# A change to a kernel

A Trainium2 kernel in raw Bass for eight cores. Each change is traced through the code before it is run; then its result is given, and at the end why.

## The inputs

From the reference program:

~~~python
kernel_name = 'mk_vit_tower_d1_tok_img256_r4_ca8fe8'
~~~

The reference program's inputs, by name, type and shape, before any split over the cores:

~~~text
x: float32 [16, 1, 224, 224]
L0_tok_W: float32 [64, 64]
L0_tok_b: float32 [64]
L0_attn_Wk: float32 [64, 64]
L0_attn_Wq: float32 [64, 64]
L0_attn_Wv: float32 [64, 64]
L0_attn_Wlr: float32 [64, 1]
L0_attn_blr: float32 [1]
L0_attn_Ws: float32 [2, 64, 64]
L0_attn_bs: float32 [2, 64]
L0_ffn_ln1_w: float32 [64]
L0_ffn_ln2_w: float32 [64]
L0_ffn_wq: float32 [64, 64]
L0_ffn_wk: float32 [32, 64]
L0_ffn_wv: float32 [32, 64]
L0_ffn_wo: float32 [64, 64]
L0_ffn_router_w: float32 [8, 64]
L0_ffn_w1: float32 [8, 170, 64]
L0_ffn_w2: float32 [8, 64, 170]
L0_ffn_w3: float32 [8, 170, 64]
~~~

## The kernel

This version passes the check below. Parts that the changes do not touch are left out, as marked.

~~~python
from contextlib import ExitStack
import numpy as np
import concourse.bass as bass
from concourse import mybir
F32 = mybir.dt.float32
F32R = mybir.dt.float32r
BF16 = mybir.dt.bfloat16
ALU = mybir.AluOpType
ACT = mybir.ActivationFunctionType
AX = mybir.AxisListType
IMAGES = 16
CORES = 8
OWN = IMAGES // CORES
# ... lines 14 to 17 left out
D = 64
# ... lines 19 to 26 left out
PAIR_W = 2 * MAIN + TAIL_W
CHUNKS = [(0, 4), (4, 7)]
HALF = IMAGES * TOK // 2
WIDE = 512
GROUP_W = [WIDE] * (HALF // WIDE) + [HALF % WIDE]
GROUPS = len(GROUP_W)
GROUP_AT = [sum(GROUP_W[:g]) for g in range(GROUPS)]
CHUNK = 128
BANK = 512
def key_chunks(qt):
    keys, n = (qt + 1) * TP, -(-(qt + 1) * TP // BANK)
# ... lines 38 to 44 left out
C_ID = 0
# ... lines 46 to 59 left out
C_ALL = C_RANK + NT * NE
F_TOK, F_KV, F_W1, F_W1T, F_KT, F_COLS = 0, D, 3 * D, 4 * D, 5 * D, 7 * D
F_BTOK, F_B0, F_B1, F_BLR, F_WLR = range(F_COLS, F_COLS + 5)
F_ALL = F_COLS + 5
def shape_constants():
    c = np.zeros((128, C_ALL), np.float32)
    c[:, C_ID:C_ID + 128] = np.eye(128)
    c[:TP, C_MASK:C_MASK + TP] = np.triu(np.full((TP, TP), NEG), 1)
    for out in range(3):
        for r in range(128):
            part, d = (r % 64) // 16, r % 16
            src = (out * 2 + r // 64) * HD + d
            low = part % 2 if out < 2 else part // 2
# ... lines 73 to 99 left out
class Steps:
    def __init__(self, eng, sem):
        self.eng, self.sem, self.start, self.n, self.base = eng, sem, 0, 0, 0
    def round(self, i, per, done=0):
        self.n, self.base = done, self.start + i * per
    def link(self, ins):
        self.n += 1
        ins.then_inc(self.sem, 1)
        self.eng.wait_ge(self.sem, self.base + self.n)
def vit_block(nc, A):
    ctx = ExitStack()
    with ctx:
# ... lines 112 to 115 left out
        con = sb("con", [128, C_ALL])
# ... lines 117 to 121 left out
        ident = con[:, C_ID:C_ID + 128]
# ... lines 123 to 156 left out
        st2 = sb("st2", [TP, 8, NT])
        kx = each("kx", [Q_ROWS, NKV, TOK], F32R)
        v1 = each("v1", [TP, NT, NKV, 32])
        mx = each("mx", [TP, NT, 32])
        mx2 = each("mx2", [TP, NT - 4, NH])
        wts = each("wts", [40, TOK], F32R)
        rt = sb("rt", [TP, 8, NT, NE])
        wt = sb("wt", [TP, NT, 40])
        first_room = ExitStack()
        def first(name, shape):
# ... lines 167 to 174 stand in the diff
        x1f = first("x1f", [128, HALF])
        eps_ln = first("eps_ln", [128, 1])
        hsq, logv, rs1 = [[wide(f"{n}_{k}") for k in range(2)] for n in ("hsq", "logv", "rs1")]
        error, dz2f, dsum, dz1f = [wide(n) for n in ("error", "dz2f", "dsum", "dz1f")]
        si2, t2, u2 = [wide(n) for n in ("si2", "t2", "u2")]
        alr_rows = first("alr_rows", [128, 2 * HALF // CHUNK])
        si1, t1, y1 = [[wide(f"{n}_{k}") for k in range(2)] for n in ("si1", "t1", "y1")]
        prod1, sum1 = wide("prod1"), wide("sum1")
        xs_rows = [first(f"xs_rows{k}", [128, 2 * WIDE // CHUNK, 2 * D]) for k in range(2)]
        dz_rows = first("dz_rows", [128, 2 * WIDE // CHUNK, 2 * D])
        mraw = first("mraw", [128, 2 * PAIRS * PAIR_W])
        own_mid = [first(f"own_mid{i}", rows) for i in range(OWN)]
        own_sq = [first(f"own_sq{i}", rows) for i in range(OWN)]
# ... lines 188 to 217 left out
        P = ctx.enter_context(nc.psum_tensor("P", [128, 8, BANK], F32))
        B_GRAD, B_VAR, B_Z1, B_KMV, B_Z2, B_DA, B_DZ2, B_XS = range(8)
# ... lines 220 to 223 left out
        def tok_cols(c):
            t0, t1 = CHUNKS[c]
            return slice(t0 * TP, t1 * TP)
        def width(c):
            return (CHUNKS[c][1] - CHUNKS[c][0]) * TP
        def in_turn(order, **stages):
            for name in order:
                next(stages[name], None)
            for stage in stages.values():
# ... lines 233 to 242 left out
        signals = {
            "loaded": "each of FIRST_LOADS has landed",
            "own_in": "the patch weights and this core's own patches have landed",
            **{f"patch_in{k}": f"sync: part {k} of all images' patches has landed" for k in range(PATCH_LOADS)},
            "later_loaded": "each of LATER_LOADS has landed",
            "pool_set": "Pool: one memset done (Pool's own order)",
            "first_set": "Pool: the memsets that the first stage reads are done",
            "set_done": "Pool: the remaining memsets are done",
            "dve_steps": "DVE: one step of a chain of dependent DVE instructions done",
            "bias_ps": "PE: mean of the patch bias",
            "fold_w_ps": "PE: both layers' weights folded with the key projection",
            "less0_ps": "PE: Wk with feature 0's row taken off the others",
            "centre_ready": "DVE: centred patch weights and bias",
            "fw_ready": "DVE: the folded first-pass weights",
            "masks_ready": "DVE: selection, identity and causal mask copies",
            "high_parts": "ACT: high part of weight block n (SPLIT)",
            "weights_split": "DVE: low part of weight block n (SPLIT)",
            "hc_ps": "PE: centred tokens of group g",
            "hsq_ready": "ACT: their squares",
            "var_ps": "PE: variance of each token, on every feature's row",
            "log_ready": "ACT: ln(variance + eps)",
            "rs1_ready": "ACT: 1 / standard deviation",
            "x1f_ready": "DVE: normalised tokens, over the group's patches",
            "own_ps": "PE: own image's tokens, token-major",
            "own_saved": "ACT: the same in SBUF",
            "own_var": "DVE: their variance",
            "own_rstd": "Pool: their 1 / standard deviation",
            "own_ready": "DVE: own image's normalised tokens",
# ... lines 271 to 283 stand in the diff
            "dsum_ready": "DVE: the same with the skip path's part",
            "pool_steps": "Pool: one step of layer 1's slope",
            "slope1_ready": "Pool: layer 1's slope",
            "dz1_ready": "DVE: layer 1's gradient, feature-major",
            "xs_turned": "PE: tokens (odd counts), silu of layer 1 (even counts) turned to rows",
            "xs_saved": "ACT: those rows in SBUF",
            "alr_ready": "ACT: tanh of the learning-rate logits",
            "dz_turned": "PE: a layer's gradient turned to rows",
            "dz_saved": "DVE: those rows times the learning rate",
            "grad_ps": "PE: group g added to the weight gradients",
            "gsum_ready": "DVE: gradient sums in SBUF",
            "gfold_ps": "PE: weight and bias gradients",
            "nws_ready": "DVE: updated weights and biases",
            "wz_ps": "PE: Wq times layer 1's new weights",
            "wz_pair_ready": "DVE: the same, block diagonal for two images",
            "w1_pair_ready": "DVE: layer 2's new weights, block diagonal",
            "query_ps": "PE: queries",
            "recall1_ps": "PE: layer 1's pre-activation",
            "recall_silu1": "ACT: its silu",
            "a1_ready": "DVE: layer 1's output",
            "recall2_ps": "PE: layer 2's pre-activation",
            "recall_silu2": "ACT: its silu",
            "recalled": "DVE: layer 2's output",
            "recalled_ps": "PE: the same turned to token rows",
            "qx_zero": "Pool: rows below the queries zeroed, then the normalised inputs x2",
            "smax_ps": "PE: one block of masked scores",
            "smax_read": "DVE: its row maximum",
            "max_ready": "DVE: all row maxima of an image",
            "mxt_ps": "PE: a chunk's maxima as rows",
            "mrow_act": "ACT: one head's maxima row, chunk 0",
            "mrow_dve": "DVE: one head's maxima row, chunk 1",
            "st_ps": "PE: two heads' shifted scores, keys on partitions",
            "exp_done": "ACT: their exponentials",
            "diag_done": "Pool: future keys of a diagonal block zeroed",
            "pv_ps": "PE: a piece's weighted values and sums",
            "pv_saved": "ACT: a chunk of them in SBUF",
            "den_ps": "PE: each head's sum on all its rows",
            "den_log": "ACT: ln of the sum",
            "rden_ready": "ACT: 1 / sum",
            "yn_ready": "DVE: attention output of a chunk",
            "wo_ps": "PE: output projection",
            "wo_used": "DVE: the residual sum",
            "var_post": "DVE: its mean square + eps",
            "rstd_post": "Pool: its 1 / root mean square",
            "rest_ready": "DVE: all residual terms but the experts",
            "post_steps": "DVE: one step of the chain in after()",
            "route_steps": "DVE: one step of the chain in route()",
            "xd2_ready": "DVE: the experts' input, each token twice",
            "xd2_ps": "PE: the same turned to features",
            "xmh_ready": "ACT: its high part",
            "xm_ready": "DVE: high | low parts",
            "logit_ps": "PE: router logits",
            "logit_read": "DVE: logits less their maximum",
            "exp_r": "ACT: their exponentials",
            "wt_ready": "DVE: the experts' weights by token",
            "wt_ps": "PE: the same turned to rows",
            "wth_ready": "ACT: their high part",
            "wts_ready": "DVE: high | low parts",
            "h1_ps": "PE: w1 products of a block",
            "silu_done": "ACT: their silu",
            "h3_ps": "PE: w3 products of a block",
            "hh_ready": "DVE: silu times w3 products",
            "bw_ps": "PE: a pair's routing weights on its rows",
            "bw_saved": "ACT: the same in SBUF",
            "y_ps": "PE: w2 products of a pair",
            "z_ready": "DVE: w2 products times routing weights",
            "z_added": "Pool: pairs summed so far (4 a chunk)",
            "fold_ps": "PE: both experts of each pair summed, token rows",
            "out_ready": "DVE: a chunk of the output",
            "out_sent": "sync: a chunk's DMA done",
        }
        S = {name: sem(name) for name in signals}
        in_memory = {
            "pre_steps": "DVE: one step of the chain in memory()",
            "xc_ready": "DVE: centred tokens",
# ... lines 359 to 361 left out
            "rstd_pre": "ACT: 1 / standard deviation, with and without the RMS norm's part",
            "xd_ready": "DVE: the attention's input, each token twice",
        }
        SM = [{name: sem(f"{name}_{i}") for name in in_memory} for i in range(OWN)]
        in_prepare = {
            "xd_ps": "PE: the same turned to features",
            "xh_ready": "ACT: its high part",
            "xs_ready": "DVE: high | low parts",
            "qk_ps": "PE: queries and keys of a chunk, then values",
            "rope_read": "DVE: a chunk's two products with cos and sin",
            "rope_done": "DVE: their sum",
            "qkh_ready": "ACT: its high part",
            "qkl_ready": "DVE: its low part",
            "v_high": "ACT: a key head's values, product of the high parts",
            "v_saved": "DVE: the values",
            "spread0_ps": "PE: chunk 0 of two heads' rows",
            "spread1_ps": "PE: chunk 1 of two heads' rows",
            "rows0_ready": "chunk 0 of those rows in SBUF",
            "rows1_ready": "chunk 1 of those rows in SBUF",
# ... lines 381 to 395 left out
        def spread_rows(eng, copy, i, o, c):
            dst, first, b = kx[i] if o == 2 else qx[i], 0 if o == 2 else 2 * o, spread_bank(i, o) + c
# ... lines 398 to 405 left out
        for k in range(2 * PAIRS):
            part = slice(k * PAIR_W, (k + 1) * PAIR_W)
# ... lines 408 to 415 left out
        def _(sp):
            for dst, src in FIRST_LOADS:
                sp.dma_start(dst, src).then_inc(S["loaded"], 16)
            for k in range(PATCH_LOADS):
                a, b = load_columns(k)
                sp.dma_start(x1f[:, a:b], A["patches"][:, a:b]).then_inc(S[f"patch_in{k}"], 16)
# ... lines 422 to 432 left out
        def _(pool):
# ... lines 434 to 452 left out
            def slope1(g):
                w, k = GROUP_W[g], g % 2
                pool.wait_ge(S["t1_ready"], g + 1)
                nc.gpsimd.tensor_tensor(prod1[:, 0:w], t1[k][:, 0:w], si1[k][:, 0:w],
                                        ALU.mult).then_inc(S["pool_steps"], 1)
                nc.gpsimd.tensor_tensor(sum1[:, 0:w], t1[k][:, 0:w], si1[k][:, 0:w],
                                        ALU.add).then_inc(S["pool_steps"], 1)
                pool.wait_ge(S["pool_steps"], 2 * g + 2)
                nc.gpsimd.tensor_tensor(y1[k][:, 0:w], sum1[:, 0:w], prod1[:, 0:w],
                                        ALU.subtract).then_inc(S["slope1_ready"], 1)
# ... lines 463 to 473 left out
            def prepare(i):
                if i:
# ... lines 476 to 480 left out
                    for k in range(OWN):
                        scale = st[k][:, 3, :].unsqueeze(2).broadcast_to(rows)
                        nc.gpsimd.tensor_tensor(x2[k][:], xc[k][:], scale, ALU.mult).then_inc(S["qx_zero"], 1)
# ... lines 484 to 489 left out
            def scores(i):
                for n, (kb, q0, q1) in enumerate(PIECES):
# ... lines 492 to 512 left out
            def experts(j):
                for n in range(27):
                    if n % 3 == 2 and n > 2:
# ... lines 516 to 526 left out
                        ins = nc.gpsimd.tensor_tensor(zacc[:, cols], before, zz[:, g % 2, 0:w], ALU.add)
                        ins.then_inc(S["z_added"], 2 if p == 1 else 1)
# ... lines 529 to 532 left out
        def _(pe):
            mm = nc.tensor.matmul
            def transposes(src, rows, b, ready):
                for c, (t0, t1) in enumerate(CHUNKS):
                    for t in range(t0, t1):
                        last = nc.tensor.transpose(P[0:rows, b + c, (t - t0) * TP:(t - t0 + 1) * TP],
                                                   src(t), ident[0:TP, 0:TP])
# ... lines 540 to 542 left out
            mm(P[:, 4, 0:1], con[:, C_MEAN:C_MEAN + 128], fraw[:, F_BTOK:F_BTOK + 1],
               start=True, stop=True).then_inc(S["bias_ps"], 1)
            for l in range(2):
                last = mm(P[:, 5, l * D:(l + 1) * D], fraw[0:D, F_KT:F_KT + 2 * D], ws[0:D, l, 0:D], start=True, stop=True)
            last.then_inc(S["fold_w_ps"], 1)
            mm(P[0:D, 6, 0:D], con[0:D, C_LESS0:C_LESS0 + D], fraw[0:D, F_KV:F_KV + D],
               start=True, stop=True).then_inc(S["less0_ps"], 1)
            def tiled(b, lhs, rhs, ready):
                for t in range(NT):
                    last = mm(P[0:TP, b, t * D:(t + 1) * D], lhs(t), rhs, start=True, stop=True)
# ... lines 553 to 558 left out
            def product(bank, weights, moving, g, first=True, last=True):
                return mm(P[:, bank, 0:GROUP_W[g]], weights, moving, start=first, stop=last)
            def centred(g):
# ... lines 562 to 564 left out
                if g >= 4:
                    pe.wait_ge(S["x1f_ready"], g - 3)
                product(g % 4, w_tok, x1f[:, cols_of(g)], g).then_inc(S["hc_ps"], 1)
            def variances(g):
                pe.wait_ge(S["hsq_ready"], g + 1)
                if OWN_FROM + 2 <= g < OWN_FROM + 2 + OWN:
                    pe.wait_ge(S["own_saved"], g - OWN_FROM - 1)
                if g >= 4:
                    pe.wait_ge(S["log_ready"], g - 3)
                product(4 + g % 4, con[:, C_MEAN:C_MEAN + 128], hsq[g % 2][:, 0:GROUP_W[g]], g).then_inc(S["var_ps"], 1)
            pe.wait_ge(S["centre_ready"], 1)
            centred(0)
            for g in range(GROUPS):
                if g + 1 < GROUPS:
                    centred(g + 1)
                if g == 0:
                    pe.wait_ge(S["fw_ready"], 1)
# ... lines 582 to 587 stand in the diff
                                               src[:, j * CHUNK:(j + 1) * CHUNK], ident)
                last.then_inc(S[turned_back], 1)
            def gradient(g):
                pe.wait_ge(S["dz_saved"], 2 * g + 2)
                pe.wait_ge(S["xs_saved"], 2 * g + 2)
                n = 2 * GROUP_W[g] // CHUNK
                for t in range(n):
                    last = mm(P[:, B_GRAD, 0:2 * D], xs_rows[g % 2][:, t, :], dz_rows[:, t, :],
                              start=g == 0 and t == 0, stop=g == GROUPS - 1 and t == n - 1)
                last.then_inc(S["grad_ps"], 1)
            def x1_to_rows(g):
                x = x1f[:, cols_of(g)]
                for j in range(GROUP_W[g] // CHUNK):
                    last = mm(P[:, B_XS, j * CHUNK:(j + 1) * CHUNK], x[:, j * CHUNK:(j + 1) * CHUNK], w_turn,
                              start=True, stop=True)
# ... lines 603 to 652 stand in the diff
                    pe.wait_ge(S["xs_saved"], 2 * g + 1)
                    to_rows(si1[g % 2], g, B_XS, "xs_turned")
            pe.wait_ge(S["gsum_ready"], 1)
            mm(P[:, B_DA, 0:D], wk_less0[0:D, :], gsum[0:D, 0:D], start=True, stop=True)
            mm(P[:, B_DA + 1, 0:D], wk_less0[:], gsum[:, D:2 * D], start=True, stop=True)
            for l in range(2):
                for half in range(2):
                    last = mm(P[half * D:(half + 1) * D, B_DZ1, l:l + 1], gsum[0:1, l * D:(l + 1) * D], ident[0:1, 0:1],
                              start=True, stop=True)
            last.then_inc(S["gfold_ps"], 1)
            pe.wait_ge(S["later_loaded"], 16 * len(LATER_LOADS))
            for c in range(2):
                mm(P[:, QUERY_BANK[c], 0:width(c)], wq_pair[:], xt[:, tok_cols(c)], start=True,
                   stop=True).then_inc(S["query_ps"], 1)
            pe.wait_ge(S["nws_ready"], 1)
            mm(P[:, 0, 0:D], wq_t[:], nws[0:D, 0, 0:D], start=True, stop=True).then_inc(S["wz_ps"], 1)
            weights_split = S["weights_split"]
            def recall():
                pe.wait_ge(S["wz_pair_ready"], 1)
                for c in range(2):
                    mm(P[:, 4 + c, 0:width(c)], wz_pair[:], xt[:, tok_cols(c)], start=True, stop=True).then_inc(S["recall1_ps"], 1)
                pe.wait_ge(S["w1_pair_ready"], 1)
                for c in range(2):
                    pe.wait_ge(S["a1_ready"], c + 1)
                    mm(P[:, 6 + c, 0:width(c)], w1_pair[:], recall_t[:, tok_cols(c)], start=True,
                       stop=True).then_inc(S["recall2_ps"], 1)
                for c, (t0, t1) in enumerate(CHUNKS):
                    pe.wait_ge(S["recalled"], c + 1)
                    for t in range(t0, t1):
                        last = nc.tensor.transpose(P[0:TP, 4 + c, (t - t0) * 128:(t - t0 + 1) * 128],
                                                   recall_t[:, t * TP:(t + 1) * TP], ident)
# ... lines 684 to 689 left out
            def prepare(i):
# ... lines 691 to 697 left out
                for c in range(2):
                    pe.wait_ge(S["xs_ready"], c + 1)
                    for k in range(2):
                        for w in (wah, wal):
                            last = mm(P[0:QK, qk_bank(i, c) + k, 0:width(c)], w[:, k * QK:(k + 1) * QK],
# ... lines 703 to 706 left out
                for t in range(NT):
                    last = mm(P[0:TP, b + 2, t * 2 * NV:(t + 1) * 2 * NV], xs[i][:, t * TP:(t + 1) * TP], wv[:],
# ... lines 709 to 711 left out
                for o in range(3):
                    for c in range(2):
# ... lines 714 to 720 left out
                        bank = spread_bank(i, o) + c
                        mm(P[:, bank, 0:width(c)], sel[0:QK, o, :], qkh[i][:, tok_cols(c)], start=True, stop=False)
                        mm(P[:, bank, 0:width(c)], sel[0:QK, 3 + o, :], qkl[i][:, tok_cols(c)], start=False,
                           stop=True).then_inc(S[f"spread{c}_ps"], 1)
                    yield
            def maxima(i):
# ... lines 727 to 731 left out
                for qt in range(NT):
                    for h in range(NH):
                        for k0, k1 in key_chunks(qt):
# ... lines 735 to 739 left out
                            last = mm(flat[0:TP, o + k0:o + k0 + wide], qx[i][:, h, qt * TP:(qt + 1) * TP],
                                      kx[i][:, h // 2, k0:k0 + wide], start=True, stop=diag >= k1)
                            if diag < k1:
                                last = mm(flat[0:TP, o + diag:o + k1], idb[:],
# ... lines 744 to 758 left out
            def scores(i):
                if i:
                    pe.wait_ge(S["exp_done"], 22)
                def weights(n):
                    kb, q0, q1 = PIECES[n]
                    for hp in range(2):
                        m = 2 * n + hp
                        if n == 0:
                            pe.wait_ge(S["mrow_act"], 4 * i + 2 * hp + 2)
                            pe.wait_ge(S["mrow_dve"], 4 * i + 2 * hp + 2)
                        if m >= 2:
                            pe.wait_ge(S["exp_done"], 22 * i + m - 1)
                        for j in range(2):
                            first_q = min(q0, q1 - LEAST)
                            last = mm(P[0:TP, (m % 2) * 2 + j, 0:q1 - first_q], kx[i][:, hp, kb * TP:(kb + 1) * TP],
                                      qx[i][:, 2 * hp + j, first_q:q1], start=True, stop=True)
                        last.then_inc(S["st_ps"], 1)
                def values(n):
# ... lines 777 to 827 left out
            def experts(j):
                def up(n):
                    c, p, k = n // 12, n // 3 % 4, n % 3
                    m = TAIL_W if k == 2 else MAIN
                    for b, ready, freed in ((2, "h1_ps", "silu_done"), (4, "h3_ps", "hh_ready")):
# ... lines 833 to 845 left out
                        for w in (wmh, wml):
                            last = mm(P[0:m, b + n % 2, 0:width(c)], w[:, o:o + m], xm[j][:, tok_cols(c)],
                                      start=(w is wmh), stop=(w is wml))
                        last.then_inc(S[ready], 1)
                def down(g):
# ... lines 851 to 857 left out
                    mm(P[:, 7, 0:w], selp[:, p, :], wts[j][:, tok_cols(c)], start=True,
# ... lines 859 to 864 left out
                    for e in range(2):
                        mm(P[64 * e:64 * e + 64, 6, 0:w], w2[:, 3 * p + e, :], hh[:, g % 2, e, 0:w], start=True,
                           stop=False)
                    for e in range(2):
                        last = mm(P[64 * e:64 * e + 64, 6, 0:w], w2[64 * e:64 * e + TAIL, 3 * p + 2, :],
# ... lines 870 to 877 left out
            def finish(j):
                for c, (t0, t1) in enumerate(CHUNKS):
# ... lines 880 to 885 left out
                    for t in range(t0, t1):
                        last = mm(fold_out(end, c, t - t0), zacc[:, t * TP:(t + 1) * TP],
                                  con[:, C_FOLD:C_FOLD + 64], start=True, stop=not end)
                    if end:
                        pe.wait_ge(S["z_ready"], 8 * OWN)
                        for t in range(t1 - t0):
                            last = mm(fold_out(end, c, t), zz[:, 1, t * TP:(t + 1) * TP],
                                      con[:, C_FOLD:C_FOLD + 64], start=False, stop=True)
# ... lines 894 to 897 left out
        def _(act):
# ... lines 899 to 907 left out
            def curve(dst, bank, func, bias, scale, w):
                return nc.scalar.activation(dst[:, 0:w], P[:, bank, 0:w], func, bias=bias, scale=scale)
            def rows_saved(dst, first, w, n, skip=0):
# ... lines 911 to 913 left out
                copy(dst[:, 0:m, first + skip:first + D], src[:, :, skip:]).then_inc(S["xs_saved"], 1)
            def squares(g):
                act.wait_ge(S["hc_ps"], g + 1)
                curve(hsq[g % 2], g % 4, ACT.Square, bias_tok[:], 1.0, GROUP_W[g]).then_inc(S["hsq_ready"], 1)
# ... lines 918 to 923 left out
            b_0, b_1 = fraw[:, F_B0:F_B0 + 1], fraw[:, F_B1:F_B1 + 1]
            squares(0)
            for g in range(GROUPS):
                w = GROUP_W[g]
                if g + 1 < GROUPS:
                    squares(g + 1)
                act.wait_ge(S["var_ps"], g + 1)
                if g >= 2:
                    act.wait_ge(S["x1f_ready"], g - 1)
                curve(logv[g % 2], 4 + g % 4, ACT.Ln, eps_ln[:], 1.0, w).then_inc(S["log_ready"], 1)
                act.wait_ge(S["log_ready"], g + 1)
                nc.scalar.activation(rs1[g % 2][:, 0:w], logv[g % 2][:, 0:w], ACT.Exp, scale=-0.5).then_inc(S["rs1_ready"], 1)
# ... lines 936 to 948 stand in the diff
                act.wait_ge(S["xs_turned"], 2 * g + 1)
                t = 2 * GROUP_AT[g] // CHUNK
                logits = P[:, B_XS, 0:w].rearrange("p (t f) -> p t f", f=D)[:, :, 0]
                nc.scalar.activation(alr_rows[:, t:t + 2 * w // CHUNK], logits, ACT.Tanh, bias=half_bias[:, 2:3],
                                     scale=0.5).then_inc(S["alr_ready"], 1)
                rows_saved(xs_rows[k], 0, w, 2 * g + 1, skip=1)
                if 1 <= g <= len(SPLIT):
                    high_part(g - 1)
# ... lines 957 to 962 stand in the diff
                    for c in range(2):
                        act.wait_ge(S[given], c + 1)
                        nc.scalar.activation(silu_t[:, tok_cols(c)], P[:, bank + c, 0:width(c)], ACT.Silu,
                                             bias=nws[:, layer, D:D + 1]).then_inc(S[done], 1)
                yield
            def memory(i):
                S = SM[i]
                if not i:
                    nc.scalar.preload_act_table_set("natural_log_exp_and_others")
                act.wait_ge(S["xc_ready"], 1)
# ... lines 973 to 998 left out
            def shift(i):
                act.wait_ge(S["mxt_ps"], 2 * i + 1)
                for h in range(NH):
                    nc.scalar.activation(qx[i][64:96, h, tok_cols(0)], P[64:96, SHIFT_BANK[i], 0:width(0)], ACT.Copy,
                                         scale=con[64:96, C_MAXROW + h:C_MAXROW + h + 1]
                                         ).then_inc(S["mrow_act"], 1)
                yield
            def scores(i):
                for n, (kb, q0, q1) in enumerate(PIECES):
# ... lines 1008 to 1046 left out
            def experts(j):
                for n in range(26):
                    if n < 24:
# ... lines 1050 to 1054 left out
                        nc.scalar.activation(su[0:r, n % 2, 0:w], P[0:r, 2 + n % 2, 0:w],
                                             ACT.Silu).then_inc(S["silu_done"], 1)
# ... lines 1057 to 1066 left out
        def _(dve):
# ... lines 1068 to 1071 left out
                return s.unsqueeze(2).broadcast_to([TP, NT, n])
            def variance(src, centre, var, link, st, sq, xc=None):
                if centre:
                    link(V.reduce_sum(st[:, 0, :], src, axis=AX.X))
                    link(V.scalar_tensor_tensor(xc, over_tiles(st[:, 0, :]), -1.0 / D, src, ALU.mult, ALU.add))
                    src = xc
                link(V.tensor_tensor(sq, src, src, ALU.mult))
                link(V.reduce_sum(st[:, 5, :], sq, axis=AX.X))
                V.tensor_scalar(st[:, 2, :], st[:, 5, :], 1.0 / D, EPS_LN if centre else EPS_RMS, ALU.mult,
                                ALU.add).then_inc(var, 1)
            dve.wait_ge(S["loaded"], 16 * len(FIRST_LOADS))
# ... lines 1083 to 1108 stand in the diff
            def low_part(n):
                raw, high, low, ln = SPLIT[n]
                dve.wait_ge(S["high_parts"], n + 1)
                V.scalar_tensor_tensor(low, raw, lnw[:, ln:ln + 1], high.bitcast(F32), ALU.mult,
                                       ALU.subtract).then_inc(S["weights_split"], 1)
            step2 = Steps(dve, S["step2"])
            for g in range(GROUPS):
                if g in OWN_AT:
                    i = OWN_AT.index(g)
                    dve.wait_ge(S["own_saved"], i + 1)
                    variance(h_of[i], True, S["own_var"], link, st[i], own_sq[i][:], own_mid[i][:])
                dve.wait_ge(S["rs1_ready"], g + 1)
                V.scalar_tensor_tensor(x1f[:, cols_of(g)], P[:, g % 4, 0:GROUP_W[g]], bias_tok[:],
                                       rs1[g % 2][:, 0:GROUP_W[g]], ALU.add, ALU.mult).then_inc(S["x1f_ready"], 1)
            for i in range(OWN):
                dve.wait_ge(S["own_rstd"], i + 1)
                V.tensor_tensor(x1_of[i], own_mid[i][:], over_tiles(st[i][:, 3, :]), ALU.mult).then_inc(S["own_ready"], 1)
            dve.wait_ge(S["later_loaded"], 16 * len(LATER_LOADS))
            dve.wait_ge(S["set_done"], 1)
            V.tensor_copy(sel[:], con[:, C_SELH:C_SELH + 768].rearrange("p (o r) -> p o r", o=6))
            V.tensor_copy(selp[:], con[0:40, C_PAIR:C_PAIR + PAIRS * 128].rearrange("p (o r) -> p o r", o=PAIRS))
            V.tensor_copy(idb[:], con[0:TP, C_ID:C_ID + TP])
            V.tensor_copy(maskb[:], con[0:TP, C_MASK:C_MASK + TP]).then_inc(S["masks_ready"], 1)
            def before_first(g):
                w = GROUP_W[g]
                dve.wait_ge(S["da_ps"], g + 1)
                V.tensor_tensor(dsum[:, 0:w], P[:, B_DA, 0:w], error[:, 0:w], ALU.add).then_inc(S["dsum_ready"], 1)
                dve.wait_ge(S["slope1_ready"], g + 1)
                dve.wait_ge(S["dsum_ready"], g + 1)
                V.scalar_tensor_tensor(dz1f[:, 0:w], y1[g % 2][:, 0:w], 1.0, dsum[:, 0:w], ALU.add,
                                       ALU.mult).then_inc(S["dz1_ready"], 1)
            def weighted_rows(g, bank, first, n):
                dve.wait_ge(S["dz_turned"], n)
                dve.wait_ge(S["alr_ready"], g + 1)
                if g >= 1:
                    dve.wait_ge(S["grad_ps"], g)
                m, t = 2 * GROUP_W[g] // CHUNK, 2 * GROUP_AT[g] // CHUNK
                src = P[:, bank, 0:GROUP_W[g]].rearrange("p (t f) -> p t f", f=D)
                rates = alr_rows[:, t:t + m].unsqueeze(2).broadcast_to([128, m, D])
                V.scalar_tensor_tensor(dz_rows[:, 0:m, first:first + D], rates, 1.0, src, ALU.add,
                                       ALU.mult).then_inc(S["dz_saved"], 1)
            for g in range(GROUPS):
                w, k = GROUP_W[g], g % 2
                if g >= 1:
# ... lines 1153 to 1172 stand in the diff
                    V.tensor_copy(xt[:, tok_cols(1)], P[:, XT_BANK + 1, 0:width(1)]).then_inc(S["xt_saved"], 1)
                if 1 <= g <= len(SPLIT):
                    low_part(g - 1)
            before_first(GROUPS - 1)
            weighted_rows(GROUPS - 1, B_DZ2, D, 2 * GROUPS - 1)
            weighted_rows(GROUPS - 1, B_DZ1, 0, 2 * GROUPS)
            link(V.tensor_scalar(nws[:], ws[:], 1.0 - LR * WD, None, ALU.mult))
            dve.wait_ge(S["grad_ps"], GROUPS)
            V.tensor_copy(gsum[:], P[:, B_GRAD, 0:2 * D]).then_inc(S["gsum_ready"], 1)
            dve.wait_ge(S["gfold_ps"], 1)
            link(V.tensor_scalar(gacc[:, :, 0:D], P[:, B_DA:B_DA + 2, 0:D], MAX_ALR / (2 * D), None, ALU.mult))
            link(V.tensor_scalar(gacc[:, :, D], P[:, B_DZ1, 0:2], MAX_ALR / (2 * D), None, ALU.mult))
            link(V.scalar_tensor_tensor(gtmp[:], gacc[:], -1.0, gacc[:], ALU.mult, ALU.max))
            link(V.tensor_scalar(gtmp[:], gtmp[:], EPS_ADAM, None, ALU.add))
            link(V.reciprocal(gtmp[:], gtmp[:]))
            link(V.scalar_tensor_tensor(gtmp[:], gacc[:], LR, gtmp[:], ALU.mult, ALU.mult))
            V.tensor_tensor(nws[:], nws[:], gtmp[:], ALU.subtract).then_inc(S["nws_ready"], 1)
            dve.wait_ge(S["wz_ps"], 1)
            for r in halves:
# ... lines 1192 to 1194 left out
            for r in halves:
# ... lines 1196 to 1198 left out
            def twice(dup, src, stats, ready, at=3):
                V.tensor_tensor(dup[:], src.unsqueeze(2).broadcast_to([TP, NT, 2, D]),
                                stats[:, at, :].unsqueeze(2).unsqueeze(3).broadcast_to([TP, NT, 2, D]),
                                ALU.mult).then_inc(ready, 1)
            def low_parts(dst, high, low, b, given, ready, i, S=S):
                r = dst.shape[0]
                for c in range(2):
                    dve.wait_ge(S[given], 2 * i + c + 1)
                    V.scalar_tensor_tensor(dst[:, tok_cols(c)], high[:, tok_cols(c)].bitcast(F32),
                                           con[0:r, low:low + 1], P[0:r, b + c, 0:width(c)], ALU.mult,
                                           ALU.add).then_inc(S[ready], 1)
            recalled_ps = S["recalled_ps"]
            pre = [Steps(dve, SM[i]["pre_steps"]) for i in range(OWN)]
            post = Steps(dve, S["post_steps"])
            router = Steps(dve, S["route_steps"])
            def recall():
                for c in range(2):
# ... lines 1216 to 1218 left out
                    V.tensor_tensor(recall_t[:, cols], silu_t[:, cols], P[:, QUERY_BANK[c], 0:width(c)],
                                    ALU.add).then_inc(S["a1_ready"], 1)
                for c in range(2):
                    cols = tok_cols(c)
                    dve.wait_ge(S["recall_silu2"], c + 1)
                    V.tensor_tensor(recall_t[:, cols], recall_t[:, cols], silu_t[:, cols], ALU.add).then_inc(S["recalled"], 1)
                yield
            def memory(i):
                S, link, stats = SM[i], pre[i].link, st[i]
                for c, (t0, t1) in enumerate(CHUNKS):
                    dve.wait_ge(recalled_ps, c + 1)
                    answer = P[0:TP, 4 + c, 0:(t1 - t0) * 128].rearrange("p (t k f) -> p t k f", k=OWN, f=D)[:, :, i, :]
                    link(V.tensor_tensor(h2[i][:, t0:t1, :], h_of[i][:, t0:t1, :], answer, ALU.add))
                link(V.reduce_sum(stats[:, 0, :], h2[i][:], axis=AX.X))
                V.scalar_tensor_tensor(xc[i][:], over_tiles(stats[:, 0, :]), -1.0 / D, h2[i][:], ALU.mult, ALU.add).then_inc(S["xc_ready"], 1)
# ... lines 1234 to 1236 left out
                V.tensor_scalar(stats[:, 1, :], stats[:, 5, :], 1.0 / D, EPS_LN, ALU.mult, ALU.add)
                V.tensor_scalar(stats[:, 2, :], stats[:, 5, :], (1.0 + EPS_RMS) / D, EPS_RMS * EPS_LN, ALU.mult,
                                ALU.add).then_inc(S["var_pre"], 1)
# ... lines 1240 to 1243 left out
            def prepare(i):
                low_parts(xs[i], xh[i], C_LOW64, 4 * i, "xh_ready", "xs_ready", 0, SP[i])
                yield
                for c in range(2):
                    cols, b = tok_cols(c), qk_bank(i, c)
                    dve.wait_ge(SP[i]["qk_ps"], c + 1)
                    V.tensor_tensor(qk[i][:, cols], P[0:QK, b, 0:width(c)], rope[:, 0, cols], ALU.mult)
                    V.tensor_tensor(qk_sin[i][:, cols], P[0:QK, b + 1, 0:width(c)], rope[:, 1, cols],
                                    ALU.mult).then_inc(SP[i]["rope_read"], 1)
                    dve.wait_ge(SP[i]["rope_read"], c + 1)
                    V.tensor_tensor(qk[i][:, cols], qk[i][:, cols], qk_sin[i][:, cols], ALU.add).then_inc(SP[i]["rope_done"], 1)
                    yield
                for c in range(2):
                    cols = tok_cols(c)
                    dve.wait_ge(SP[i]["qkh_ready"], c + 1)
                    V.tensor_tensor(qkl[i][:, cols], qk[i][:, cols], qkh[i][:, cols].bitcast(F32),
                                    ALU.subtract).then_inc(SP[i]["qkl_ready"], 1)
# ... lines 1261 to 1263 left out
                for g in range(NKV):
                    last = V.tensor_tensor(v1[i][:, :, g, 0:HD], v1[i][:, :, g, 0:HD], v[:, :, 1, g, :], ALU.add)
# ... lines 1266 to 1271 left out
            def maxima(i):
                f = 0
                for qt in range(NT):
                    for h in range(NH):
                        for k0, k1 in key_chunks(qt):
                            dve.wait_ge(S["smax_ps"], FILLS * i + f + 1)
                            o = RING[i][f % len(RING[i])] * BANK
                            part = mx2[i][:, qt - 4, h:h + 1] if k0 else mx[i][:, qt, h:h + 1]
                            V.reduce_max(part, flat[0:TP, o:o + k1 - k0], axis=AX.X).then_inc(S["smax_read"], 1)
# ... lines 1281 to 1287 left out
            def shift(i):
                dve.wait_ge(S["mxt_ps"], 2 * i + 2)
                for h in range(NH):
                    V.tensor_scalar(qx[i][64:96, h, tok_cols(1)], P[64:96, SHIFT_BANK[i] + 1, 0:width(1)],
                                    con[64:96, C_MAXROW + h:C_MAXROW + h + 1], None,
                                    ALU.mult).then_inc(S["mrow_dve"], 1)
                yield
            rank = con[0:TP, C_RANK:C_RANK + NT * NE].rearrange("p (t e) -> p t e", e=NE)
            def after(i):
# ... lines 1297 to 1299 left out
                for c in range(2):
                    dve.wait_ge(S["rden_ready"], 2 * i + c + 1)
                    V.tensor_tensor(yn[:, tok_cols(c)], pv[:, tok_cols(c)], yn[:, tok_cols(c)],
                                    ALU.mult).then_inc(S["yn_ready"], 1)
                yield
                dve.wait_ge(S["wo_ps"], i + 1)
                V.tensor_tensor(x2[i][:], x2[i][:], tiles(b), ALU.add).then_inc(S["wo_used"], 1)
# ... lines 1307 to 1309 left out
                V.tensor_tensor(h2[i][:], h2[i][:], x2[i][:], ALU.add).then_inc(S["rest_ready"], 1)
# ... lines 1311 to 1315 left out
            def route(i):
# ... lines 1317 to 1325 left out
                V.tensor_tensor(rs(0), rs(2), over_tiles(st2[:, 0, :], NE), ALU.subtract).then_inc(S["logit_read"], 1)
# ... lines 1327 to 1357 left out
            def experts(j):
                for n in range(27):
                    m = n - 1
                    if 0 <= m < 24:
# ... lines 1362 to 1368 left out
                        V.tensor_tensor(hh[0:r, g % 2, m % 3, 0:w], su[0:r, m % 2, 0:w],
                                        P[0:r, 4 + m % 2, 0:w], ALU.mult).then_inc(S["hh_ready"], 1)
                    if n % 3 == 2 and n > 2:
# ... lines 1372 to 1377 left out
                        V.tensor_tensor(zz[:, g % 2, 0:w], bw[:, g % 2, 0:w], P[:, 6, 0:w],
                                        ALU.mult).then_inc(S["z_ready"], 1)
                    yield
            def finish(j):
                for c, (t0, t1) in enumerate(CHUNKS):
# ... lines 1383 to 1385 left out
                    V.tensor_tensor(x2[j][:, t0:t1, :], h2[j][:, t0:t1, :], folded, ALU.add).then_inc(S["out_ready"], 1)
                    yield
            second_pass(recall, memory, prepare, maxima, shift, scores, after, route, spread, experts, finish)
LOAD_FROM = [0, 1, 3, 6, 9, GROUPS]
# ... lines 1390 to 1396 left out
def load_columns(k):
    first, end = LOAD_FROM[k], LOAD_FROM[k + 1]
    return GROUP_AT[first], GROUP_AT[end - 1] + GROUP_W[end - 1]
def cols_of(g):
    return slice(GROUP_AT[g], GROUP_AT[g] + GROUP_W[g])
# ... lines 1402 to 1406 left out
def lay_out(x, L0_tok_W, L0_tok_b, L0_attn_Wk, L0_attn_Wq, L0_attn_Wv, L0_attn_Wlr, L0_attn_blr, L0_attn_Ws,
# ... lines 1408 to 1411 left out
    halves = np.concatenate([patches[:, :HALF], patches[:, HALF:]], 0)
# ... lines 1413 to 1415 left out
    same = lambda a: a.reshape(-1, 1)
    fw = np.concatenate([twice(L0_tok_W.T), twice(L0_attn_Wk), twice(L0_attn_Wv), twice(L0_attn_Ws[1]),
# ... lines 1418 to 1439 left out
    con, rope = shape_constants()
# ... lines 1441 to 1465 left out
~~~

## The check

Each version is built for the chip and then run in the instruction-level simulator with its race detector on. The run must end, and the outputs must be finite and agree with the reference within bounds. A version can fail by a data race, a semaphore race, a deadlock, NaN or inf, wrong values, a read of memory that it has not written, or a refusal by the build. The simulator fills memory that was never written with NaN and refuses most reads of bytes that still belong to an earlier tile.

## Change 1, to the kernel above

~~~diff
--- before.py
+++ after.py
@@ -167,8 +167,11 @@
             return first_room.enter_context(nc.sbuf_tensor(name, shape, F32))
         wide = lambda name: first(name, [128, WIDE])
         fraw = first("fraw", [128, F_ALL])
-        fw = first("fw", [128, 7, 128])
-        w_tok, w_z1, w_kmv, w_turn, w_kw1, w_w1, w_w1t = [fw[:, k, :] for k in range(7)]
+        fw = first("fw", [128, 2, 128])
+        w_z1, w_kw1, w_kmv, w_w1t = [first(n, [128, D]) for n in ("w_z1", "w_kw1", "w_kmv", "w_w1t")]
+        w_tok, w_turn = [fw[:, k, :] for k in range(2)]
+        w_w1 = fraw[:, F_W1:F_W1 + D]
+        halves = [slice(a, a + D) for a in (0, D)]
         fmean = first("fmean", [128, 1])
         bias_tok = first("bias_tok", [128, 1])
         half_bias = first("half_bias", [128, 3])
@@ -271,13 +274,13 @@
             "xt_ps": "PE: both own images' normalised tokens, feature-major",
             "xt_saved": "ACT, then DVE: one chunk of them in SBUF",
             "z1_ps": "PE: layer 1's pre-activation",
-            "kmv_ps": "PE: keys - values",
+            "kmv_ps": "PE: keys - values + silu of layer 1",
             "z2_ps": "PE: layer 2's pre-activation",
             "si1_ready": "ACT: silu of layer 1",
             "t1_ready": "ACT: tanh for layer 1's slope",
             "si2_ready": "ACT: silu of layer 2",
             "t2_ready": "ACT: tanh for layer 2's slope",
-            "kmv_used": "DVE: keys - values read",
+            "kmv_used": "DVE: the whole error, in SBUF",
             "step2": "DVE: one step of layer 2's error and slope",
             "dz2_ready": "DVE: layer 2's gradient, feature-major",
             "da_ps": "PE: the gradient handed to layer 1's output",
@@ -582,6 +585,14 @@
                 variances(g)
                 if OWN_FROM <= g < OWN_FROM + OWN:
                     own_tokens(g - OWN_FROM)
+            def same_half(bank, weights, moving, g, first, last):
+                for r in halves:
+                    ins = mm(P[r, bank, 0:GROUP_W[g]], weights(r), moving[r, :], start=first, stop=last)
+                return ins
+            def other_half(bank, weights, moving, g, first, last):
+                for k, r in enumerate(halves):
+                    ins = mm(P[halves[1 - k], bank, 0:GROUP_W[g]], weights[r, :], moving[r, :], start=first, stop=last)
+                return ins
             def to_rows(src, g, bank, turned_back):
                 for j in range(GROUP_W[g] // CHUNK):
                     last = nc.tensor.transpose(P[:, bank, j * CHUNK:(j + 1) * CHUNK],
@@ -603,50 +614,52 @@
                 last.then_inc(S["xs_turned"], 1)
             pe.wait_ge(S["set_done"], 1)
             pe.wait_ge(S["x1f_ready"], GROUPS - 2)
-            product(B_Z1, w_z1, x1f[:, cols_of(0)], 0).then_inc(S["z1_ps"], 1)
+            other_half(B_Z1, w_z1, x1f[:, cols_of(0)], 0, True, True).then_inc(S["z1_ps"], 1)
             for g in range(GROUPS + 1):
                 if g < GROUPS:
-                    x = x1f[:, cols_of(g)]
+                    x, s1 = x1f[:, cols_of(g)], si1[g % 2][:, 0:GROUP_W[g]]
                     if g >= 1:
                         pe.wait_ge(S["t2_ready"], g)
-                    if g == 0:
+                    else:
                         pe.wait_ge(S["log_ready"], GROUPS)
-                    product(B_Z2, w_kw1, x, g, last=False)
-                    if g == 0:
-                        pe.wait_ge(S["x1f_ready"], GROUPS)
                 if g >= 1:
                     pe.wait_ge(S["dz2_ready"], g)
                     if g == 1:
                         pe.wait_ge(S["xt_saved"], 2)
                     if g >= 2:
                         pe.wait_ge(S["dsum_ready"], g - 1)
-                    product(B_DA, w_w1t, dz2f[:, 0:GROUP_W[g - 1]], g - 1).then_inc(S["da_ps"], 1)
+                if g < GROUPS:
+                    other_half(B_Z2, w_kw1, x, g, True, False)
+                if g >= 1:
+                    same_half(B_DA, lambda r: w_w1t[r, :], dz2f[:, 0:GROUP_W[g - 1]], g - 1, True,
+                              True).then_inc(S["da_ps"], 1)
                     if g >= 2:
                         pe.wait_ge(S["dz_saved"], 2 * g - 3)
                     to_rows(dz2f, g - 1, B_DZ2, "dz_turned")
                 if g < GROUPS:
                     if g == 0:
-                        product(B_KMV, w_kmv, x, g).then_inc(S["kmv_ps"], 1)
+                        pe.wait_ge(S["x1f_ready"], GROUPS)
+                    else:
+                        pe.wait_ge(S["kmv_used"], g)
                     pe.wait_ge(S["si1_ready"], g + 1)
-                    product(B_Z2, w_w1, si1[g % 2][:, 0:GROUP_W[g]], g, first=False).then_inc(S["z2_ps"], 1)
+                    other_half(B_KMV, w_kmv, x, g, True, False)
+                    same_half(B_Z2, lambda r: w_w1[r, :], s1, g, False, True).then_inc(S["z2_ps"], 1)
                     if g >= 1:
-                        pe.wait_ge(S["kmv_used"], g)
-                        product(B_KMV, w_kmv, x, g).then_inc(S["kmv_ps"], 1)
+                        pe.wait_ge(S["xs_saved"], 2 * g)
+                    x1_to_rows(g)
                 if g >= 1:
                     pe.wait_ge(S["dz1_ready"], g)
                     if g >= 2:
                         pe.wait_ge(S["dz_saved"], 2 * g - 2)
                     to_rows(dz1f, g - 1, B_DZ1, "dz_turned")
-                if g < GROUPS:
-                    if g >= 1:
-                        pe.wait_ge(S["xs_saved"], 2 * g)
-                    x1_to_rows(g)
                 if g == 0:
                     pe.wait_ge(S["own_ready"], OWN)
                     transposes(lambda t: x1_pair[:, t, :, :].rearrange("p i f -> p (i f)"), 128, XT_BANK, S["xt_ps"])
                 if g + 1 < GROUPS:
                     pe.wait_ge(S["t1_ready"], g + 1)
-                    product(B_Z1, w_z1, x1f[:, cols_of(g + 1)], g + 1).then_inc(S["z1_ps"], 1)
+                    other_half(B_Z1, w_z1, x1f[:, cols_of(g + 1)], g + 1, True, True).then_inc(S["z1_ps"], 1)
+                if g < GROUPS:
+                    same_half(B_KMV, lambda r: ident[r, r], s1, g, False, True).then_inc(S["kmv_ps"], 1)
                 if g >= 1:
                     gradient(g - 1)
                 if g < GROUPS:
@@ -936,13 +949,16 @@
                 if OWN_FROM <= g < OWN_FROM + OWN:
                     own_saved(g - OWN_FROM)
             act.wait_ge(S["set_done"], 1)
-            for g in range(GROUPS):
+            def layer1(g):
                 w, k = GROUP_W[g], g % 2
                 act.wait_ge(S["z1_ps"], g + 1)
                 if g >= 2:
                     act.wait_ge(S["slope1_ready"], g - 1)
                 curve(si1[k], B_Z1, ACT.Silu, b_0, 1.0, w).then_inc(S["si1_ready"], 1)
                 curve(t1[k], B_Z1, ACT.Tanh, half_bias[:, 0:1], 0.5, w).then_inc(S["t1_ready"], 1)
+            layer1(0)
+            for g in range(GROUPS):
+                w, k = GROUP_W[g], g % 2
                 act.wait_ge(S["z2_ps"], g + 1)
                 curve(si2, B_Z2, ACT.Silu, b_1, 1.0, w).then_inc(S["si2_ready"], 1)
                 curve(t2, B_Z2, ACT.Tanh, half_bias[:, 1:2], 0.5, w).then_inc(S["t2_ready"], 1)
@@ -957,6 +973,8 @@
                 if g == 0:
                     act.wait_ge(S["xt_ps"], 1)
                     copy(xt[:, tok_cols(0)], P[:, XT_BANK, 0:width(0)]).then_inc(S["xt_saved"], 1)
+                if g + 1 < GROUPS:
+                    layer1(g + 1)
                 rows_saved(xs_rows[k], D, w, 2 * g + 2)
             def recall():
                 for layer, (bank, given, done) in enumerate(((4, "recall1_ps", "recall_silu1"), (6, "recall2_ps", "recall_silu2"))):
@@ -1083,26 +1101,23 @@
             dve.wait_ge(S["first_set"], 1)
             link(V.reduce_sum(fmean[:], fraw[:, F_TOK:F_TOK + D], axis=AX.X))
             link(V.tensor_scalar(fmean[:], fmean[:], -1.0 / D, None, ALU.mult))
-            halves = [slice(a, a + D) for a in (0, D)]
             for r in halves:
                 V.tensor_scalar(w_tok[r, r], fraw[r, F_TOK:F_TOK + D], fmean[r, :], None, ALU.add)
             dve.wait_ge(S["bias_ps"], 1)
             V.tensor_tensor(bias_tok[:], fraw[:, F_BTOK:F_BTOK + 1], P[:, 4, 0:1], ALU.subtract).then_inc(S["centre_ready"], 1)
             dve.wait_ge(S["fold_w_ps"], 1)
-            for r in halves:
-                V.tensor_copy(w_z1[r, r], P[r, 5, 0:D])
-                V.tensor_copy(w_kw1[r, r], P[r, 5, D:2 * D])
+            V.tensor_copy(w_z1[:], P[:, 5, 0:D])
+            V.tensor_copy(w_kw1[:], P[:, 5, D:2 * D])
             dve.wait_ge(S["less0_ps"], 1)
             for half in range(2):
                 last = V.tensor_copy(wk_less0[0:D, half * D:(half + 1) * D], P[0:D, 6, 0:D])
             last.then_inc(S["fw_ready"], 1)
             for n, r in enumerate(halves):
-                a = n * D
-                V.tensor_tensor(w_kmv[r, r], fraw[r, F_KV:F_KV + D], fraw[r, F_KV + D:F_KV + 2 * D], ALU.subtract)
-                V.tensor_copy(w_turn[r, a + 1:a + D], con[r, C_ID + a + 1:C_ID + a + D])
-                V.tensor_copy(w_turn[r, a:a + 1], fraw[r, F_WLR:F_WLR + 1])
-                V.tensor_copy(w_w1[r, r], fraw[r, F_W1:F_W1 + D])
-                V.tensor_scalar(w_w1t[r, r], fraw[r, F_W1T:F_W1T + D], 0.5, None, ALU.mult)
+                a, o = n * D, (1 - n) * D
+                V.tensor_copy(w_turn[r, o + 1:o + D], con[r, C_ID + a + 1:C_ID + a + D])
+                V.tensor_copy(w_turn[r, o:o + 1], fraw[r, F_WLR:F_WLR + 1])
+            V.tensor_tensor(w_kmv[:], fraw[:, F_KV:F_KV + D], fraw[:, F_KV + D:F_KV + 2 * D], ALU.subtract)
+            V.tensor_scalar(w_w1t[:], fraw[:, F_W1T:F_W1T + D], 0.5, None, ALU.mult)
             V.tensor_scalar(half_bias[:], fraw[:, F_B0:F_B0 + 3], 0.5, None, ALU.mult)
             for half in range(2):
                 V.tensor_copy(wk_less0[D:2 * D, half * D:(half + 1) * D], con[D:2 * D, C_ID + D:C_ID + 2 * D])
@@ -1153,20 +1168,18 @@
                     before_first(g - 1)
                     weighted_rows(g - 1, B_DZ2, D, 2 * g - 1)
                     weighted_rows(g - 1, B_DZ1, 0, 2 * g)
-                dve.wait_ge(S["si1_ready"], g + 1)
-                dve.wait_ge(S["kmv_ps"], g + 1)
-                V.tensor_tensor(error[:, 0:w], P[:, B_KMV, 0:w], si1[k][:, 0:w], ALU.add).then_inc(S["kmv_used"], 1)
                 dve.wait_ge(S["t2_ready"], g + 1)
                 V.scalar_tensor_tensor(u2[:, 0:w], t2[:, 0:w], -1.0, si2[:, 0:w], ALU.add,
                                        ALU.mult).then_inc(S["step2"], 1)
-                dve.wait_ge(S["kmv_used"], g + 1)
-                V.tensor_tensor(error[:, 0:w], error[:, 0:w], si2[:, 0:w], ALU.add).then_inc(S["step2"], 1)
-                step2.n += 2
-                dve.wait_ge(S["step2"], step2.n - 1)
+                step2.n += 1
+                dve.wait_ge(S["step2"], step2.n)
                 V.scalar_tensor_tensor(u2[:, 0:w], t2[:, 0:w], 1.0, u2[:, 0:w], ALU.add,
                                        ALU.subtract).then_inc(S["step2"], 1)
+                dve.wait_ge(S["kmv_ps"], g + 1)
+                V.tensor_tensor(error[:, 0:w], P[:, B_KMV, 0:w], si2[:, 0:w], ALU.add).then_inc(S["kmv_used"], 1)
                 step2.n += 1
                 dve.wait_ge(S["step2"], step2.n)
+                dve.wait_ge(S["kmv_used"], g + 1)
                 V.tensor_tensor(dz2f[:, 0:w], u2[:, 0:w], error[:, 0:w], ALU.mult).then_inc(S["dz2_ready"], 1)
                 if g == 0:
                     dve.wait_ge(S["xt_ps"], 2)
~~~

### Trace

1. Hunks in order.
 - Buffers: `fw` goes from [128,7,128] to [128,2,128]. `w_z1, w_kw1, w_kmv, w_w1t` become separate [128,64] tensors, `w_w1` becomes a view of `fraw`, and `halves` moves to the outer scope.
 - Signals: two comments change.
 - PE: adds `same_half` and `other_half`. Banks B_Z1 (2), B_KMV (3), B_Z2 (4) and B_DA (5) are fed by pairs of K=64 matmuls. `x1_to_rows` moves up, and the silu is added in B_KMV through `ident[r, r]`.
 - ACT: `layer1(g+1)` moves into trip g, before the second `rows_saved`.
 - DVE setup: whole-column copies, and `w_turn` filled off the diagonal.
 - DVE loop: one PSUM read of the whole error, and `step2` counts 2 per trip.

2. Names and space. `fraw` is created just above its new view. `halves` is a local of `vit_block`, so the PE and DVE closures find it, and the removed DVE assignment does not shadow it. Columns go from 896 to 256 + 4·64 = 512, so usage shrinks. Later tensors in the room shift by 1536 bytes; what is laid over them afterwards is in left-out lines.

3. Who writes the weights? `w_z1[:]` and `w_kw1[:]` copy `P[:, 5, ...]`, all 128 rows, written by the matmul whose lhsT `fraw[0:D, F_KT:F_KT + 2 * D]` has 128 columns. Both precede `fw_ready`. `w_kmv` and `w_w1t` are full-height DVE writes before every `x1f_ready` increment, and PE waits for `x1f_ready` GROUPS-2 before this loop. `w_w1` is DMA data. Nothing in the four is left unwritten. Only `w_tok` and `w_turn` still need zeros; the memset lines are left out, but DVE fills both after `first_set`, as it did.

4. Is each operand legal? For `other_half`, k=0: lhsT and rhs are on partitions 0:64, out is `P[64:128]`. For k=1: operands on 64:128, out on 0:64. Starts 0 and 64 are allowed, M=64, N≤512 fp32 is one bank. The Trainium skill's PSUM page warns of two row tiles in one bank × quadrant at once. The two matmuls of a helper write quadrants {2,3} and {0,1}, so they are disjoint. For one quadrant of B_Z2 the order at g=0 is row tile 64 → 0:64, then two B_KMV matmuls, the second also on row tile 64, then row tile 0 → 0:64. The second Z2 write on that quadrant follows a KMV matmul that itself queues behind the first on the same row tile, so no overlap appears. B_KMV's pair is separated by `same_half` Z2, `x1_to_rows` and more.

5. Accumulation. In Z2, `start=True` clears only the quadrants written; the other half's start cannot clear them. Then `same_half(..., False, True)` adds on both halves. KMV does the same, with the silu added later in the trip. Nothing else writes bank 3 or 4 between, since `x1_to_rows` is bank 7, z1 is bank 2 and dz2 is bank 6. B_DZ1's definition is left out. It cannot have been bank 3, because the old order wrote KMV(g), then dz1(g-1), before DVE read KMV(g).

6. Do the halves stay consistent? z1, z2, error, dz2 and dz1 of image half n sit on the opposite partitions. `same_half` for W1, W1T and the identity keeps that. The si1, dz2f and dz1f transposes put half 1 in columns 0:64. `x1_to_rows` multiplies by `w_turn`: for n=1, a=64, o=0, rows 64:128 have the identity at columns 1:64 and WLR at column 0, so half 1 also lands in 0:64. For n=0 it is columns 64:128. The logit stays at feature 0 of each 64. `alr_rows`, `xs_rows` and `dz_rows` therefore pair the same token, and `gradient` sums over all t. Biases on the two halves are built by `same`/`twice`, whose body is partly left out, but no half-specific bias is visible.

7. Trip g=0. PE: z1(0), `log_ready`, Z2 first part, `x1f_ready` GROUPS, `si1_ready` 1, KMV, z2_ps=1, x rows (xs_turned 1), xt, `t1_ready` 1, z1_ps=2, kmv_ps=1, wait xs_saved 1, silu rows. ACT: layer1(0), si2, t2, rows (xs_saved 1), xt copy, layer1(1) needing z1_ps 2, then xs_saved 2. DVE: t2_ready 1, u2, kmv_ps 1, error, dz2_ready 1, xt. No circle: z1_ps 2 needs only `t1_ready` 1 and `own_ready`.

8. Middle trip g=3. PE needs t2_ready 3, dz2_ready 3, dsum_ready 2; issues Z2, da_ps=3; dz_saved 3; dz_turned 5; kmv_used 3; si1_ready 4. ACT gave the last in its trip 2, after z1_ps 4 (PE trip 2) and slope1_ready 2 (Pool, from t1_ready 2). Then z2_ps=4, and xs_saved 6, which ACT posts after layer1(3) using xs_turned 6 from trip 2. dz1_ready 3 comes from DVE before_first(2), with da_ps 3 and slope1_ready 3. Then dz_saved 4, dz_turned 6, z1_ps 5, kmv_ps 4. DVE reaches `kmv_ps` 4 only after weighted rows that need dz_turned 6, already issued. It runs through.

9. Last trip g=GROUPS=G. dz2_ready G, DA, dz_saved 2G-3, dz1_ready G, dz_saved 2G-2, then gradient with dz_saved 2G and xs_saved 2G. All are produced; the `s1` and `x` uses are guarded.

10. Does the earlier layer1(g+1) overwrite live data? si1 of g-1 is read by PE for Z2, KMV and to_rows, all before z1(g+1) in PE order; TensorE completes matmuls in program order, and ACT waits for z1_ps g+2. Pool's read is covered by slope1_ready g. DVE no longer reads si1. y1 of g-1 is read before dz1_ready g, which PE awaits before z1(g+1). All covered.

11. Other reuse. si2/t2 for g are written after z2_ps g+1, which follows `pe.wait_ge(S["dz2_ready"], g)` and kmv_used g. KMV(g) is overwritten only after kmv_used g+1. `error` is rewritten after dsum(g-1), which DVE awaited. Z2's overwrite follows t2_ready g. B_XS: x rows wait for xs_saved 2g, silu rows for 2g+1. xs_rows of g-2 was consumed in PE trip g-1, before xs_turned 2g+1.

12. DVE chain. `step2` goes 2g+1 (wait), then 2g+2 (wait), with a `kmv_used` wait before `dz2f`. si2 read by the error add is ordered by `t2_ready`, a later ACT instruction in a strict FIFO. `error` takes one PSUM input and one SBUF input, which is legal.

13. Weighing. No fault follows from the printed lines. The riskiest new access is ACT's early write of si1/t1 in trip g, closed by `act.wait_ge(S["z1_ps"], g + 1)` inside `layer1`, together with `slope1_ready`. What remains is the left-out memsets and the shifted room. The forecast is a pass.

Verdict before the run: it passes the check (chance of passing: 84 in 100).

### Result

The version failed with a data race.

~~~text
PsumBankConflict: PSUM bank conflict (core 0): PE WRITE(P) and the earlier PE WRITE(P) both use PSUM bank 4, partitions 0-31, and nothing orders them: the earlier instruction is PE instruction #48 and engine PE is only synchronized with PE instructions through #46. PSUM collision: two Tensor Engine matmuls from different row tiles (stationary operands at SBUF partitions 64 and 0, tiling mode 64x64) write the same PSUM bank quadrant (partitions 0-63 and 0-63) without ordering. The PE array runs different row tiles of one tiling mode concurrently; on trn2 this is NRT error 1004 (PSUM_COLLISION) at 4 or more fp32 columns per matmul and silently wrong sums at 1-2 columns.
Prior Instruction I-405 :  PE Matmult out=[dt.float32@P_set+2048:[[4096, 64], [1, 512]]] in=[dt.float32@x1f_set+401408:[[6272, 64], [1, 512]], dt.float32@w_kw1_set+4096:[[64, 64], [1, 64]]] start_tensor_calc=True stop_tensor_calc=False tile_size=(64, 64) tile_position=(64, 0) 
Current Instruction I-410 :  PE Matmult out=[dt.float32@P_set+2048:[[4096, 64], [1, 512]]] in=[dt.float32@si1_0_set:[[512, 64], [1, 512]], dt.float32@fraw_set+192:[[453, 64], [1, 64]]] start_tensor_calc=False stop_tensor_calc=True tile_size=(64, 64) tile_position=(0, 0) 
~~~

## Trying a fix

Step 4 found this row-tile crossing but took the queue behind KMV for an order. PE instruction #48 is `other_half`'s second Z2 matmul, x1f and w_kw1 at partition 64. The later one reads si1_0 and fraw at partition 0, also into bank 4. B_KMV's pair crosses too; one self-wait orders both.

~~~diff
--- before.py
+++ after.py
@@ -275,5 +275,5 @@
             "xt_saved": "ACT, then DVE: one chunk of them in SBUF",
             "z1_ps": "PE: layer 1's pre-activation",
-            "kmv_ps": "PE: keys - values + silu of layer 1",
+            "kmv_ps": "PE: keys - values (odd counts), silu of layer 1 added (even counts)",
             "z2_ps": "PE: layer 2's pre-activation",
             "si1_ready": "ACT: silu of layer 1",
@@ -643,5 +643,6 @@
                         pe.wait_ge(S["kmv_used"], g)
                     pe.wait_ge(S["si1_ready"], g + 1)
-                    other_half(B_KMV, w_kmv, x, g, True, False)
+                    other_half(B_KMV, w_kmv, x, g, True, False).then_inc(S["kmv_ps"], 1)
+                    pe.wait_ge(S["kmv_ps"], 2 * g + 1)
                     same_half(B_Z2, lambda r: w_w1[r, :], s1, g, False, True).then_inc(S["z2_ps"], 1)
                     if g >= 1:
@@ -1176,5 +1177,5 @@
                 V.scalar_tensor_tensor(u2[:, 0:w], t2[:, 0:w], 1.0, u2[:, 0:w], ALU.add,
                                        ALU.subtract).then_inc(S["step2"], 1)
-                dve.wait_ge(S["kmv_ps"], g + 1)
+                dve.wait_ge(S["kmv_ps"], 2 * g + 2)
                 V.tensor_tensor(error[:, 0:w], P[:, B_KMV, 0:w], si2[:, 0:w], ALU.add).then_inc(S["kmv_used"], 1)
                 step2.n += 1
~~~

The KMV pair is issued after the Z2 pair, so the wait for 2g+1 orders both before either `same_half` addition. Across trips, `t2_ready` and `kmv_used` already order banks 4 and 3. The wait needs only earlier PE work, so it adds no circle. DVE now needs 2g+2, and `kmv_used` holds the next increment back. The risks are a left-out use of `kmv_ps` and a second fault that the first one hid, such as the memsets or the shifted room. Chance of passing: 85 in 100.

The patched version passed the check.

The run bears out the cause, and the check finds no second fault behind the first. The patched version, not run on a chip, cures both pairs and keeps the whole change, with more order than needed. The Z2 addition now also waits for the KMV pair and gives up its overlap with it. An increment on the Z2 pair with its own wait, plus a later wait before the `ident[r, r]` product, would keep that overlap. That the B_KMV pair needed order was not tested alone.

## Why change 1 failed

The PSUM page of the Trainium skill gives the rule that decides the case: different row tiles may not write one bank × quadrant at the same time, and software has to order them. Before the change, `product` passed all 128 rows, hence one row tile, so queue order was enough. A chip is open to harm wherever the two writes overlap: the page measured error 1004 at four or more fp32 columns per matmul, and these writes have up to 512.

The trace in hindsight. Step 4 had the right rule and quadrants but closed them wrongly: "the second Z2 write on that quadrant follows a KMV matmul that itself queues behind the first on the same row tile, so no overlap appears". A place in the queue is no completion wait across row tiles. At g=0 the waits printed between the two writes, `x1f_ready` and `si1_ready`, count work of DVE and ACT that does not depend on the early Z2 product, and that product carried no increment. Step 4 closed B_KMV by saying that other matmuls lie between, which names no completion wait either. Step 13 then found no fault in the printed lines and named ACT's early write as the riskiest access. Step 10 leaned on matmuls that complete in program order. That lets one increment on a later matmul cover earlier ones, as in the patched version, but it does not replace the wait between two row tiles. Step 5's accumulation holds only once the two writes are ordered.

To carry over. When matmuls of fewer than 128 rows write one PSUM bank × quadrant, accumulating or not, compare the row tiles, given by the operands' start partitions, of the writes there. Where they differ in one tiling mode, look for an explicit PE drain between the two writes, or a PE wait that the later write follows and that cannot pass before the earlier matmul is complete. The wait may count an increment carried by that matmul or by a later one, or one from another engine that itself waited for such an increment, as `t2_ready` does across trips.
